# A change to a kernel

A Trainium2 kernel in raw Bass. Each change is traced through the code before it is run; then its result is given, and at the end why.

## The inputs

From the reference program:

~~~python
kernel_name = 'mk_sandwich_d1_jaxref_r2_9c4913'
~~~

The reference program's inputs, by name, type and shape:

~~~text
L0_attn_x: float32 [4, 2048, 512]
L0_attn_Wq: float32 [512, 512]
L0_attn_Wk: float32 [512, 512]
L0_attn_Wv: float32 [512, 512]
L0_attn_Wg: float32 [512, 512]
L0_attn_Wb: float32 [512, 512]
L0_attn_Wa: float32 [16, 512]
L0_attn_dt_bias: float32 [16]
L0_attn_A_log: float32 [16]
L0_attn_norm_w: float32 [32]
L0_attn_Wo: float32 [512, 512]
L0_attn_bo: float32 [512]
L0_ffn_col_emb: float32 [16, 512]
L0_ffn_gate_w1: float32 [512, 256]
L0_ffn_gate_b1: float32 [256]
L0_ffn_gate_w2: float32 [256, 16]
L0_ffn_gate_b2: float32 [16]
L0_ffn_W_cols: float32 [16, 512, 128]
L0_ffn_b_cols: float32 [16, 128]
L0_ffn_proj_w: float32 [2048, 512]
L0_ffn_proj_b: float32 [512]
L0_ffn_ln_g: float32 [512]
L0_ffn_ln_b: float32 [512]
~~~

## The kernel

This version passes the check below. Parts that the changes do not touch are left out, as marked.

~~~python
import math
from contextlib import ExitStack
import concourse.bass as bass
from concourse import mybir
F32 = mybir.dt.float32
I32 = mybir.dt.int32
U32 = mybir.dt.uint32
ALU = mybir.AluOpType
ACT = mybir.ActivationFunctionType
AX = mybir.AxisListType
B, L, D = 4, 2048, 512
H, DH = 16, 32
P = 128
KD = D // P
HP = P // DH
T = 64
NT = L // T
BL = P // T
TB = B // BL
BT = B * T
C = DH
NC = T // C
CS = C // 2
G = KD * B
NP = 5
E, N = 16, 128
HID = 256
ROWS = B * L
XSW = D + 4
SHARE = ROWS + 2 * P
PADROW = E // 2 * SHARE
MQ = 4
NM = -(-(ROWS // P + E - 1) // MQ) * MQ
RSQRT_GUESS = float(0x5f3759df)
NEG = -1.0e30
WID = [CS - 1 - s for s in range(CS - 1)]
# ... lines 37 to 40 left out
GU = G // 2
NW = 3
TURNS = [("pair", 0, 1, i) for i in range(len(PACKS))] + [
    ("xT", 0), ("xT", 1), ("qk", 0), ("rms", 0), ("alpha",), ("qk", 1), ("rms", 1), ("ss", 0)] + [
    ("pair", 1, 0, i) for i in range(len(PACKS))] + [
    ("wo", 0), ("wo", 1), ("qk", 2), ("ss", 1), ("G", 0), ("G", 1), ("qk", 3)] + [
    ("pair", 1, 1, i) for i in range(len(PACKS))] + [
    ("ss", 2), ("gate", 0), ("ss", 3), ("gate", 1), ("beta", 0), ("xfT", 0), ("xfT", 1), ("beta", 1), ("hid",)] + [
    ("pair", 0, 0, i) for i in range(len(PACKS))] + [
    ("v", 0), ("logits",), ("v", 1), ("rank",)]
BANK = {use: n % NW for n, use in enumerate(TURNS)}
class Chain:
    def __init__(self, eng, sem):
        self.eng, self.sem, self.n = eng, sem, 0
    def __call__(self, ins, behind=0):
        self.n += 1
        ins.then_inc(self.sem, 1)
        self.eng.wait_ge(self.sem, self.n - behind)
    def restart(self):
        self.eng.sem_inc(self.sem, -self.n)
        self.n = 0
def sandwich_kernel(nc, x, w_in, wa, dt_bias, a_log, norm_w, wo, bo, col_emb, gw1, gb1, gw2, gb2,
                    w_cols, b_cols, proj_w, proj_b, ln_g, ln_b,
                    c_sq, c_sel, c_mask, c_iota, c_pad, c_tok, c_row, c_col, out, xs_dram):
    with ExitStack() as ctx:
        def sb(name, shape, dt=F32):
            return ctx.enter_context(nc.sbuf_tensor(name, shape, dt))
        def ps(name, shape):
            return ctx.enter_context(nc.psum_tensor(name, shape, F32))
        def sem(name):
            return ctx.enter_context(nc.semaphore(name))
        squares = sb("squares", [P, 5, P])
        ident, blk1, ucum, ustrict, ones = (squares[:, i, :] for i in range(5))
# ... lines 74 to 76 left out
        w_sb = sb("w_sb", [P, KD, NP * D])
        wa_sb = sb("wa_sb", [P, KD, H])
        dtb = sb("dtb", [P, H])
        neg_a = sb("neg_a", [P, H])
        nw = sb("nw", [P, 1])
        wo_sb = sb("wo_sb", [P, KD, D])
        bo_sb = sb("bo_sb", [P, D])
        gw1_sb = sb("gw1_sb", [P, KD, HID])
        gb1_sb = sb("gb1_sb", [P, HID // P])
        gw2_sb = sb("gw2_sb", [P, HID // P, E])
        gb2_sb = sb("gb2_sb", [P, E])
        ceT = sb("ceT", [P, KD, E])
# ... lines 89 to 94 stand in the diff
        stats = sb("stats", [P, TB, 6])
        mv = sb("mv", [P, TB, 2])
        ve = sb("ve", [P, TB])
        rstd = sb("rstd", [P, TB])
        nt1 = sb("nt1", [P, TB])
        nmr = sb("nmr", [P, TB])
        x_rstd = sb("x_rstd", [P, TB])
        x_nmr = sb("x_nmr", [P, TB])
        alog = sb("alog", [P, 4, TB * H])
        la = sb("la", [P, TB, H])
# ... lines 105 to 109 left out
        qr = [sb(f"qr{n}", [P, GU * T]) for n in range(2)]
# ... lines 111 to 115 left out
        A = [sb(f"A{c}", [P, G, 2, C]) for c in range(NC)]
# ... lines 117 to 126 left out
        y = sb("y", [P, TB, D])
        x1 = sb("x1", [P, TB, D])
# ... lines 129 to 135 left out
        slot = sb("slot", [P, TB], I32)
# ... lines 137 to 142 left out
        xfT = xn[:].rearrange("p b d -> p (b d)").rearrange("p (k t) -> p k t", k=KD)
# ... lines 144 to 152 left out
        def side_by_side(flat, at, n, width):
            return [flat[:, at + i * width:at + (i + 1) * width] for i in range(n)]
        wc = [a.rearrange("p (k n) -> p k n", k=KD) for a in side_by_side(w_flat, 0, MQ, D)]
        pw = side_by_side(w_flat, MQ * D, MQ, D)
        pb_sb, lg_sb, lb_sb = side_by_side(w_flat, 2 * MQ * D, 3, D)
        xs = side_by_side(w_flat, (2 * MQ + 3) * D, MQ, XSW)
        pad = w_flat[:, (2 * MQ + 3) * D + MQ * XSW:(2 * MQ + 3) * D + (MQ + 1) * XSW]
        xsb = [a[:, n * D:(n + 1) * D] for a in (vT_flat, beta_flat) for n in range(2)]
        ya = [a[:, n * D:(n + 1) * D] for a in (eg_flat, dec_flat) for n in range(2)]
        z = side_by_side(sel_flat, 0, MQ, D)
# ... lines 163 to 179 stand in the diff
        uq = ps("uq", [P, G, C])
        su = ps("su", [P, G, DH])
        kkq_flat = kkq[:].rearrange("p g a t -> p (g a t)")
        m_tp = [w[:] for w in work[0:2]]
        m_hp = [a[:].rearrange("p g t -> p (g t)")[:, 0:P] for a in (uk, uq)]
        m_yp = [kkq_flat[:, n * D:(n + 1) * D] for n in range(2)]
        loaded = sem("loaded")
        dve_step, act_step, pool_step = sem("dve_step"), sem("act_step"), sem("pool_step")
        names = """x_loaded xt_free xres_loaded x1_free x1_ready store_done
            x_norm_ready norm_ready xn_ready xT_full xT_ready alpha_full la_e_ready la_l_ready la_ready lax_ready
            G_full g_copied gT_ready diff_ready dec_ready eg_ready
            qk_full q_sq_ready ss_full q_r_ready qraw_free kq_free kq_ready_pe kq_ready_p
            v_full beta_full gate_full vb_ready beta_ready vb_free gate_ready sg_free
            pair_full pr_copied pr_ready pairs_free kkq_full kkq_free A_ready kt_ready kd_ready kqd_ready
            uk_full uq_free corr_full delT_ready S_ready S_ready_p su_full Sd_ready o_full
            o_sq_ready rms_full o_r_ready ctx_raw o_copied ctx_ready wo_full zn_ready y_ready
# ... lines 196 to 202 stand in the diff
        work_free = [sem(f"work{i}_free") for i in range(NW)]
        def bank(*use):
            return work[BANK[use]][:]
        def bank_free(*use):
            return work_free[BANK[use]]
        def unit(a, hp):
            return a[:, hp * GU:(hp + 1) * GU]
        def flat(a):
            return a.rearrange("p g t -> p (g t)")
        def per_chunk(a):
            return a.rearrange("p (g c t) -> p g c t", g=GU, c=NC)
        block = ctx.enter_context(nc.Block())
# ... lines 215 to 217 left out
        loads = [
            (squares[:], c_sq), (sel[:], c_sel), (mask[:], c_mask), (iota[:], c_iota), (tok0[:], c_tok), (krow[:], c_row), (col[:], c_col),
# ... lines 220 to 230 left out
        def _(sp):
            for dst, src in loads:
                sp.dma_start(dst, src).then_inc(loaded, 16)
            def load_tokens(i):
                sp.wait_ge(s["xt_free"], 1)
                sp.sem_inc(s["xt_free"], -1)
                for bl in range(BL):
                    sp.dma_start(xt[bl * T:(bl + 1) * T], x_v[bl, bass.ds(i, 1)].rearrange("i t b d -> (i t) b d"))\
                        .then_inc(s["x_loaded"], 16)
            def add_and_store(i):
                sp.wait_ge(s["x1_free"], 1)
                sp.sem_inc(s["x1_free"], -1)
                for bl in range(BL):
                    sp.dma_start(x1[bl * T:(bl + 1) * T], x_v[bl, bass.ds(i, 1)].rearrange("i t b d -> (i t) b d"))\
                        .then_inc(s["xres_loaded"], 16)
                sp.wait_ge(s["x1_ready"], 1)
                sp.sem_inc(s["x1_ready"], -1)
                for bl in range(BL):
                    sp.dma_start(out_v[bl, bass.ds(i, 1)].rearrange("i t b d -> (i t) b d"), x1[bl * T:(bl + 1) * T])\
                        .then_inc(s["store_done"], 16)
                sp.wait_ge(s["store_done"], 16 * BL)
                sp.sem_inc(s["store_done"], -(16 * BL))
            load_tokens(0)
            load_tokens(1)
            with sp.Fori(0, NT - 2) as i:
# ... lines 256 to 260 left out
            sp.wait_ge(s["table_ready"], 1)
            sp.sem_inc(s["table_ready"], -1)
            for dst, src in ((pad, c_pad), (pb_sb, proj_b.partition_broadcast(P)), (lg_sb, ln_g.partition_broadcast(P)),
                             (lb_sb, ln_b.partition_broadcast(P))):
                sp.dma_start(dst, src).then_inc(s["m_pad"], 16)
            sp.wait_ge(s["m_pad"], 64)
            sp.sem_inc(s["m_pad"], -64)
            for e in range(E):
                behind = nc.sync.value_load(cnt[0:1, e:e + 1], min_val=0, max_val=PADROW)
                sp.dma_start(xs_dram[bass.ds(behind, P)], pad).then_inc(s["m_pad"], 16)
            sp.dma_start(xs_dram[PADROW:PADROW + P], pad).then_inc(s["m_pad"], 16)
            sp.wait_ge(s["m_pad"], 16 * (E + 1))
            sp.sem_inc(s["m_pad"], -(16 * (E + 1)))
            sp.wait_ge(s["scat_done"], 16 * TB * NT)
            with sp.Fori(0, NM // MQ) as q:
                for u in range(MQ):
                    e_m = nc.sync.value_load(tab[0:1, 0, bass.ds(q * MQ + u, 1)], min_val=0, max_val=E - 1)
# ... lines 278 to 283 stand in the diff
                    sp.dma_start(wc[u], w_cols[bass.ds(e_m, 1)].rearrange("e (k p) n -> p (e k) n", p=P))\
                        .then_inc(m_wc[u], 16)
                    sp.dma_start(bc[:, u:u + 1], b_cols[bass.ds(e_m, 1)].rearrange("e n o -> (e n) o"))\
                        .then_inc(m_wc[u], 16)
                    sp.dma_start(pw[u], proj_w[bass.ds(e_m, 1)].rearrange("e n d -> (e n) d")).then_inc(m_wc[u], 16)
        @block.tensor
        def _(pe):
            def into(*use):
                pe.wait_ge(bank_free(*use), 1)
                pe.sem_inc(bank_free(*use), -1)
                return bank(*use)
            def project(name, j, hp, half):
# ... lines 296 to 298 left out
                for f in range(KD):
                    mm = pe.matmul(w[:, half * BT:(half + 1) * BT], w_sb[:, f, j * D + hg * P:j * D + (hg + 1) * P],
                                   xT[:, f, :], start=(f == 0), stop=(f == KD - 1))
                if half:
                    mm.then_inc(s[name + "_full"], 1)
# ... lines 304 to 308 left out
            def turn(name, src, n):
                w = into(name, n)
                for half in range(2):
                    f = 2 * n + half
                    for tb in range(TB):
                        mm = pe.transpose(w[:, half * BT + tb * P:half * BT + (tb + 1) * P], src[:, tb, f * P:(f + 1) * P], ident)
                mm.then_inc(s[name + "_full"], 1)
            def on_tiles(half, full, product):
                for g in range(half * GU, (half + 1) * GU):
                    for h in range(HP):
                        mm = product(g, slice(DH * h, DH * h + DH), slice(DH * h, DH * h + CS))
                if half and full:
                    mm.then_inc(s[full], 1)
# ... lines 322 to 327 left out
            def spread_pairs(c, j, i):
                w = into("pair", c, j, i)
                o = 0
                for t0 in PACKS[i]:
                    n = G * WID[t0]
                    mm = pe.matmul(w[:, o:o + n], sel[:, j * CS + t0, :], A[c][:, :, 0, j * CS + t0 + 1:(j + 1) * CS],
                                   start=(o == 0), stop=True, skip_group_check=True)
                    o += n
                mm.then_inc(s["pair_full"], 1)
# ... lines 337 to 368 left out
            def log_alpha(tb):
                w = bank("alpha") if tb else into("alpha")
                for f in range(KD):
                    mm = pe.matmul(w[:, tb * H:(tb + 1) * H], xT[:, f, tb * P:(tb + 1) * P], wa_sb[:, f, :],
                                   start=(f == 0), stop=(f == KD - 1))
                if tb == TB - 1:
                    mm.then_inc(s["alpha_full"], 1)
            def decays(hp):
                w = into("G", hp)
                for half in range(2):
                    hg = 2 * hp + half
                    for tb in range(TB):
                        mm = pe.matmul(w[:, half * BT + tb * P:half * BT + (tb + 1) * P],
                                       lax[:, tb, hg * HP:(hg + 1) * HP, :].rearrange("p h e -> p (h e)"), ucum,
                                       start=True, stop=True)
                mm.then_inc(s["G_full"], 1)
# ... lines 385 to 389 left out
            def output_projection(tb):
                w = into("wo", tb)
                for hg in range(KD):
                    mm = pe.matmul(w, flat(ctxT[:, hg * B + tb * BL:hg * B + (tb + 1) * BL, :]), wo_sb[:, hg, :],
                                   start=(hg == 0), stop=(hg == KD - 1))
                mm.then_inc(s["wo_full"], 1)
            def gate_hidden():
                w = into("hid")
                for n in range(HID // P):
                    for f in range(KD):
                        mm = pe.matmul(w[:, n * BT:(n + 1) * BT], gw1_sb[:, f, n * P:(n + 1) * P], xfT[:, f, :],
                                       start=(f == 0), stop=(f == KD - 1))
                mm.then_inc(s["hid_full"], 1)
            def gate_logits(tb):
# ... lines 404 to 407 left out
                tok = slice(tb * P, (tb + 1) * P)
                for f in range(KD):
                    pe.matmul(w[:, tb * 2 * E:tb * 2 * E + E], xfT[:, f, tok], ceT[:, f, :],
                              start=(f == 0), stop=(f == KD - 1))
                for n in range(HID // P):
                    mm = pe.matmul(w[:, tb * 2 * E + E:(tb + 1) * 2 * E], hT[:, n, tok], gw2_sb[:, n, :],
                                   start=(n == 0), stop=(n == HID // P - 1))
                if tb == TB - 1:
                    mm.then_inc(s["logits_full"], 1)
            def ranks():
# ... lines 418 to 425 left out
                for tb in range(TB):
                    mm = pe.matmul(w[:, TB * E:(TB + 1) * E], ones, oh[:, tb, :], start=False, stop=(tb == TB - 1),
                                   skip_group_check=True)
                mm.then_inc(s["rank_full"], 1)
# ... lines 430 to 574 left out
            pe.wait_ge(loaded, ALL)
            pe.wait_ge(s["ce_n"], 1)
            pe.sem_inc(s["ce_n"], -1)
            for k in range(KD):
                mm = pe.transpose(work[0][:, k * E:(k + 1) * E], ce[:, k * P:(k + 1) * P], ident[0:E, 0:E])
            mm.then_inc(s["ce_T"], 1)
            step(1, False, False, True)
            step(0, True, False, True)
            with pe.Fori(0, NT // 2 - 1):
                step(1, True, True, True)
                step(0, True, True, True)
# ... lines 586 to 619 stand in the diff
            def load_ln_exp():
                nc.scalar.preload_act_table_set("natural_log_exp_and_others")
            def norm_tokens(dst, src, r, nm, ready):
                for tb in range(TB):
                    link(nc.scalar.activation(dst[:, tb, 0:D], src[:, tb, :], ACT.Identity,
                                              scale=r[:, tb:tb + 1], bias=nm[:, tb:tb + 1]))
                    act.sem_inc(ready, 1)
            def copy_pairs(c, j):
                act.wait_ge(s["pairs_free"], 1)
                act.sem_inc(s["pairs_free"], -1)
                for i, pack in enumerate(PACKS):
# ... lines 631 to 633 left out
                    link(nc.scalar.activation(pairs[j][:, OFF[pack[0]]:OFF[pack[0]] + n], bank("pair", c, j, i)[:, 0:n], ACT.Copy))
                    act.sem_inc(bank_free("pair", c, j, i), 1)
                act.sem_inc(s["pr_copied"], 1)
            def copy_outputs(c):
                act.wait_ge(s["o_full"], 1)
                act.sem_inc(s["o_full"], -1)
                link(nc.scalar.activation(oT[:, :, c * C:(c + 1) * C], uq[:], ACT.Copy))
                act.sem_inc(s["uq_free"], 1)
            def copy_turned(name, dst, ready, n):
                act.wait_ge(s[name + "_full"], 1)
                act.sem_inc(s[name + "_full"], -1)
                link(nc.scalar.activation(dst[:, 2 * n:2 * n + 2, :].rearrange("p k t -> p (k t)"), bank(name, n), ACT.Copy))
                act.sem_inc(bank_free(name, n), 1)
                act.sem_inc(ready, 1)
            def copy_and_square(n):
# ... lines 649 to 652 left out
                link(nc.scalar.activation(qraw[n % 2][:], bank("qk", n), ACT.Copy))
# ... lines 654 to 656 left out
            def inverse_norm(n):
                r = qr[n % 2][:]
# ... lines 659 to 662 left out
                nc.scalar.activation(r, r, ACT.Exp, scale=-0.5, **({"bias": lnq[:]} if n < 2 else {}))\
                    .then_inc(s["q_r_ready"], 1)
            def copy_decays(hp, p_next):
# ... lines 666 to 668 left out
                link(nc.scalar.activation(gsb[hp], w, ACT.Copy))
# ... lines 670 to 681 left out
            def inverse_rms(hp):
                r = qr[hp][:]
                act.wait_ge(s["rms_full"], 1)
                act.sem_inc(s["rms_full"], -1)
                link(nc.scalar.activation(r, bank("rms", hp), ACT.Ln, scale=1.0 / DH, bias=eps6[:]))
# ... lines 687 to 692 left out
            def copy_values(hp):
                act.wait_ge(s["v_full"], 1)
                act.sem_inc(s["v_full"], -1)
                link(nc.scalar.activation(flat(unit(vT, hp)), bank("v", hp), ACT.Copy))
                act.sem_inc(bank_free("v", hp), 1)
            def step(p, chain, after, ahead):
# ... lines 699 to 716 left out
                if ahead:
# ... lines 718 to 720 left out
                    nc.scalar.activation(alog[:, 3, :], alog[:, 2, :], ACT.Ln, bias=1.0).then_inc(s["la_l_ready"], 1)
# ... lines 722 to 756 left out
                if after:
# ... lines 758 to 761 left out
                    for tb in range(TB):
                        link(nc.scalar.activation(junk[:, tb, :], xfw[:, tb, 0:D], ACT.Square, accum_out=ssq[:, tb:tb + 1]))
# ... lines 764 to 780 left out
                if after:
                    act.wait_ge(s["hid_full"], 1)
                    act.sem_inc(s["hid_full"], -1)
                    for n in range(HID // P):
                        link(nc.scalar.activation(hT[:, n, :], bank("hid")[:, n * BT:(n + 1) * BT], ACT.Gelu, bias=gb1_sb[:, n:n + 1]))
# ... lines 786 to 807 left out
            link(nc.scalar.activation(neg_a[:], neg_a[:], ACT.Exp))
            act.sem_inc(s["setup_a"], 1)
            link(nc.scalar.activation(junk[0:E, 0, :], ce, ACT.Square, accum_out=ce_s[:, 0:1]))
            act.sem_inc(s["ce_sq"], 1)
            link.restart()
            step(1, False, False, True)
            step(0, True, False, True)
            with act.Fori(0, NT // 2 - 1):
                step(1, True, True, True)
                step(0, True, True, True)
# ... lines 818 to 837 stand in the diff
            link = Chain(pool, pool_step)
            def decay_state(p, c):
                pool.wait_ge(s["S_ready_p"], 1)
                pool.sem_inc(s["S_ready_p"], -1)
                nc.gpsimd.tensor_tensor(Sd[:], S[:], eg_end[p][:, :, c:c + 1].to_broadcast([P, G, DH]), ALU.mult)\
                    .then_inc(s["Sd_ready"], 1)
            def decay_k_and_q(c):
                link(nc.gpsimd.tensor_tensor(kqd[c][:], kq[:, :, c], eg[:, :, c * C:(c + 1) * C].unsqueeze(2).to_broadcast([P, G, 2, C]),
                                             ALU.mult))
                pool.sem_inc(s["kqd_ready"], 1)
            def pairs_times_beta(c, j):
                pool.wait_ge(s["pr_copied"], 1)
                pool.sem_inc(s["pr_copied"], -1)
                for t0 in range(CS - 1):
                    a = pairs[j][:, OFF[t0]:OFF[t0] + G * WID[t0]].rearrange("p (g t) -> p g t", g=G)
                    t = c * C + j * CS + t0 + 1
                    ins = nc.gpsimd.tensor_tensor(a, a, beta[:, :, t:t + WID[t0]], ALU.mult)
                ins.then_inc(s["pr_ready"], 1)
            def step(p, chain, after, ahead, added):
                if chain:
# ... lines 858 to 863 left out
                    for c in range(NC):
                        link(nc.gpsimd.tensor_tensor(kd[c][:], kd[c][:], dec[:, :, c * C + C - 1:c * C + C].to_broadcast([P, G, C]),
                                                     ALU.mult))
                        pool.sem_inc(s["kd_ready"], 1)
                if ahead:
                    pool.wait_ge(s["la_ready"], 1)
                    pool.sem_inc(s["la_ready"], -1)
                    nc.gpsimd.tensor_copy(lax, la[:].unsqueeze(3).to_broadcast([P, TB, H, DH])).then_inc(s["lax_ready"], 1)
                if after:
                    for hp in range(2):
                        pool.wait_ge(s["o_copied"], 1)
                        pool.sem_inc(s["o_copied"], -1)
                        nc.gpsimd.tensor_tensor(unit(ctxT, hp), unit(ctxT, hp), unit(silu[1 - p], hp), ALU.mult)\
# ... lines 877 to 879 left out
                if after:
                    pool.wait_ge(s["xres_loaded"], 16 * BL)
                    pool.sem_inc(s["xres_loaded"], -(16 * BL))
                    for tb in range(TB):
                        pool.wait_ge(s["zn_ready"], 1)
                        pool.sem_inc(s["zn_ready"], -1)
                        link(nc.gpsimd.tensor_tensor(x1[:, tb, :], x1[:, tb, :], y[:, tb, :], ALU.add))
                    pool.sem_inc(s["y_ready"], 1)
                    pool.sem_inc(s["x1_ready"], 1)
                if ahead:
                    for hp in range(2):
# ... lines 891 to 893 left out
                        link(nc.gpsimd.tensor_tensor(d, gsb[hp], gT[hp], ALU.subtract))
                        dt = d.rearrange("p (n t) -> p n t", t=C)
                        link(nc.gpsimd.tensor_tensor(dt, dt, mask[:].unsqueeze(1).to_broadcast([P, GU * NC, C]), ALU.add))
# ... lines 897 to 906 left out
                    pool.wait_ge(s["beta_ready"], 2)
                    pool.sem_inc(s["beta_ready"], -2)
                    pairs_times_beta(0, 0)
                if after:
                    pool.wait_ge(s["slot_ready"], 1)
                    pool.sem_inc(s["slot_ready"], -1)
                    for tb in range(TB):
                        nc.gpsimd.indirect_dma_start(
                            xs_dram, bass.IndirectOffsetOnAxis(ap=slot[:, tb:tb + 1].bitcast(U32), axis=0),
                            xfw[:, tb, :], None).then_inc(s["scat_done"], 16)
# ... lines 917 to 922 stand in the diff
            pool.sem_inc(s["base_ready"], 1)
            for n in ("xt_free", "x1_free", "kkq_free", "uq_free", "sg_free", "S_ready_p"):
                pool.sem_inc(s[n], 1)
            for f in work_free:
                pool.sem_inc(f, 1)
            for n in ("pairs_free", "qraw_free"):
                pool.sem_inc(s[n], 2)
            link.restart()
            ROW = 16 * TB
            step(1, False, False, True, None)
            step(0, True, False, True, None)
            with pool.Fori(0, NT // 2 - 1) as i:
                step(1, True, True, True, i * (2 * ROW) + ROW)
                step(0, True, True, True, i * (2 * ROW) + 2 * ROW)
            step(1, True, True, False, (NT - 1) * ROW)
            step(0, False, True, False, NT * ROW)
# ... lines 939 to 968 stand in the diff
            link = Chain(dve, dve_step)
            v = nc.vector
            turns = (slice(0, G // 2), slice(G // 2, G))
            def rsqrt(r, var, t):
                link(v.tensor_scalar(r.bitcast(I32), var.bitcast(I32), -0.5, RSQRT_GUESS, ALU.mult, ALU.add))
                for _ in range(3):
                    link(v.tensor_tensor(t, r, r, ALU.mult))
                    link(v.scalar_tensor_tensor(t, t, -0.5, var, ALU.mult, ALU.mult))
                    link(v.scalar_tensor_tensor(r, t, 1.5, r, ALU.add, ALU.mult))
            def token_stats(src, tb):
                link(v.bn_stats(stats[:, tb, :], src[:, tb, :]))
                link(v.bn_aggr(mv[:, tb, :], stats[:, tb, :]))
            def token_norm(r, nm, ready):
                link(v.tensor_scalar(ve[:], mv[:, :, 1], 1e-5, None, ALU.add))
                rsqrt(r[:], ve[:], nt1[:])
                link(v.scalar_tensor_tensor(nm[:], mv[:, :, 0], -1.0, r[:], ALU.mult, ALU.mult))
# ... lines 985 to 991 left out
            def decay_products(c):
                dve.wait_ge(s["kkq_full"], 1)
                dve.sem_inc(s["kkq_full"], -1)
                link(v.tensor_tensor(A[c][:], kkq[:], dec[:, :, c * C:(c + 1) * C].unsqueeze(2).to_broadcast([P, G, 2, C]), ALU.mult))
                dve.sem_inc(s["kkq_free"], 1)
                dve.sem_inc(s["A_ready"], 1)
            def solve_half(c, j):
                h = slice(j * CS, (j + 1) * CS)
                th = slice(c * C + j * CS, c * C + (j + 1) * CS)
                for g in turns:
                    link(v.tensor_tensor(Ut[:, g], vT[:, g, th], uk[:, g, h], ALU.subtract), behind=1)
                for g in turns:
                    link(v.tensor_tensor(U[:, g, h], Ut[:, g], beta[:, g, th], ALU.mult), behind=1)
# ... lines 1005 to 1009 left out
                for t0 in range(CS - 1):
                    n, at = WID[t0], j * CS + t0
                    pr = pairs[j][:, OFF[t0]:OFF[t0] + G * n].rearrange("p (g t) -> p g t", g=G)
                    for g in turns:
                        link(v.tensor_tensor(Ut[:, g, 0:n], pr[:, g], U[:, g, at:at + 1].to_broadcast([P, G // 2, n]),
                                             ALU.mult), behind=1)
                    for g in turns:
                        link(v.tensor_tensor(U[:, g, at + 1:at + 1 + n], U[:, g, at + 1:at + 1 + n], Ut[:, g, 0:n],
                                             ALU.subtract), behind=1)
# ... lines 1019 to 1022 left out
            def add_to_state():
# ... lines 1024 to 1027 left out
                link(v.tensor_tensor(S[:], Sd[:], su[:], ALU.add))
                dve.sem_inc(s["S_ready"], 1)
                dve.sem_inc(s["S_ready_p"], 1)
            def scale(n):
# ... lines 1032 to 1034 left out
                link(v.tensor_tensor(unit(kq, hp)[:, :, :, 1 - j, :], per_chunk(qraw[n % 2][:]), per_chunk(qr[n % 2][:]), ALU.mult))
# ... lines 1036 to 1038 left out
            def alpha_argument():
                dve.wait_ge(s["alpha_full"], 1)
                dve.sem_inc(s["alpha_full"], -1)
                link(v.tensor_tensor(alog[:, 0, :].rearrange("p (b h) -> p b h", b=TB),
                                     bank("alpha")[:, 0:TB * H].rearrange("p (b h) -> p b h", b=TB),
                                     dtb[:].unsqueeze(1).to_broadcast([P, TB, H]), ALU.add))
                dve.sem_inc(bank_free("alpha"), 1)
                link(v.scalar_tensor_tensor(alog[:, 1, :], alog[:, 0, :], -1.0, alog[:, 0, :], ALU.mult, ALU.max))
                dve.sem_inc(s["la_e_ready"], 1)
            def log_alpha():
                dve.wait_ge(s["la_l_ready"], 1)
                dve.sem_inc(s["la_l_ready"], -1)
                link(v.scalar_tensor_tensor(alog[:, 1, :], alog[:, 0, :], 0.0, alog[:, 3, :], ALU.max, ALU.add))
                link(v.tensor_tensor(la[:], alog[:, 1, :].rearrange("p (b h) -> p b h", b=TB),
                                     neg_a[:].unsqueeze(1).to_broadcast([P, TB, H]), ALU.mult))
                dve.sem_inc(s["la_ready"], 1)
            def normed_outputs(hp):
                dve.wait_ge(s["o_r_ready"], 1)
                dve.sem_inc(s["o_r_ready"], -1)
                link(v.scalar_tensor_tensor(flat(unit(ctxT, hp)), flat(unit(oT, hp)), nw[:], qr[hp][:], ALU.mult, ALU.mult))
                dve.sem_inc(s["ctx_raw"], 1)
                dve.sem_inc(s["o_copied"], 1)
            def choose_columns():
# ... lines 1062 to 1064 left out
                link(v.tensor_tensor(lt[:, 1], lw[:, :, 1, :], gb2_sb[:].unsqueeze(1).to_broadcast([P, TB, E]), ALU.add))
                dve.sem_inc(s["lg_ready"], 1)
                link(v.tensor_tensor(lt[:, 0], lw[:, :, 0, :], rstd[:].unsqueeze(2).to_broadcast([P, TB, E]), ALU.mult))
# ... lines 1068 to 1070 left out
                link(v.tensor_scalar(lt[:, 1], lt[:, 1], 0.5, 0.5, ALU.mult, ALU.add))
                link(v.tensor_tensor(lt[:, 0], lt[:, 0], lt[:, 1], ALU.add))
                link(v.tensor_reduce(l1[:, 0, :], lt[:, 0], AX.X, ALU.max))
                link(v.tensor_tensor(lt[:, 2], lt[:, 0], l1[:, 0, :].unsqueeze(2).to_broadcast([P, TB, E]), ALU.subtract))
                dve.sem_inc(s["d_ready"], 1)
                link(v.tensor_scalar(lt[:, 4], lt[:, 2], 0.0, -float(E), ALU.is_ge, ALU.mult))
                link(v.tensor_tensor(lt[:, 4], lt[:, 4], iota[:].unsqueeze(1).to_broadcast([P, TB, E]), ALU.add))
                link(v.tensor_reduce(l1[:, 1, :], lt[:, 4], AX.X, ALU.min))
                link(v.tensor_tensor(oh[:], lt[:, 4], l1[:, 1, :].unsqueeze(2).to_broadcast([P, TB, E]), ALU.is_equal))
# ... lines 1080 to 1082 left out
                link(v.tensor_reduce(l1[:, 2, :], lt[:, 3], AX.X, ALU.add))
                link(v.reciprocal(xfw[:, :, D], l1[:, 2, :]))
                link(v.tensor_copy(xfw[:, :, D + 1], tokf[:]))
                link(v.tensor_scalar(tokf[:], tokf[:], float(T), None, ALU.add))
                link(v.memset(xfw[:, :, D + 2:XSW], 0.0))
            def rows_of_tokens():
# ... lines 1089 to 1091 left out
                link(v.tensor_tensor(lt[:, 5], w[:, 0:TB * E].rearrange("p (b e) -> p b e", b=TB),
                                     base[:].unsqueeze(1).to_broadcast([P, TB, E]), ALU.add))
                link(v.tensor_tensor(base[:], base[:], w[:, TB * E:(TB + 1) * E], ALU.add))
                dve.sem_inc(bank_free("rank"), 1)
                link(v.tensor_tensor(lt[:, 5], lt[:, 5], col[:, 1, :].unsqueeze(1).to_broadcast([P, TB, E]), ALU.mult))
                link(v.tensor_tensor(lt[:, 5], lt[:, 5], col[:, 0, :].unsqueeze(1).to_broadcast([P, TB, E]), ALU.add))
                link(v.tensor_tensor(lt[:, 5], lt[:, 5], oh[:], ALU.mult))
                link(v.tensor_reduce(slotf[:], lt[:, 5], AX.X, ALU.add))
                link(v.tensor_copy(slot[:], slotf[:]))
                dve.sem_inc(s["slot_ready"], 1)
            def step(p, chain, after, ahead):
# ... lines 1103 to 1128 left out
                if after:
                    for tb in range(TB):
                        dve.wait_ge(s["wo_full"], 1)
                        dve.sem_inc(s["wo_full"], -1)
                        link(v.tensor_tensor(y[:, tb, :], bank("wo", tb), bo_sb[:], ALU.add))
# ... lines 1134 to 1156 left out
                if ahead:
                    scale(2)
                    scale(3)
                    for hp in range(2):
                        dve.wait_ge(s["gate_ready"], 1)
                        dve.sem_inc(s["gate_ready"], -1)
                        link(v.tensor_tensor(flat(unit(silu[1 - p], hp)), bank("gate", hp), sg[:], ALU.mult))
# ... lines 1164 to 1174 left out
                if after:
# ... lines 1176 to 1178 left out
                    rsqrt(rstd[:], ve[:], nt1[:])
# ... lines 1180 to 1187 left out
            link(v.memset(lnq[:], -0.5 * math.log(DH)))
# ... lines 1189 to 1191 left out
            link(v.tensor_scalar(neg_a[:], neg_a[:], -1.0, None, ALU.mult))
# ... lines 1193 to 1195 left out
            rsqrt(ce_s[:, 2:3], ce_s[:, 1:2], ce_s[:, 3:4])
            link(v.tensor_scalar(ce, ce, ce_s[:, 2:3], None, ALU.mult))
# ... lines 1198 to 1200 left out
            link(v.tensor_copy(ceT[:].rearrange("p k e -> p (k e)"), work[0][:, 0:KD * E]))
            dve.wait_ge(s["base_ready"], 1)
            dve.sem_inc(s["base_ready"], -1)
            link(v.tensor_copy(tokf[:], tok0[:]))
            next_tokens_norm()
            link.restart()
            step(1, False, False, True)
            step(0, True, False, True)
            with dve.Fori(0, NT // 2 - 1):
                step(1, True, True, True)
                step(0, True, True, True)
# ... lines 1212 to 1218 stand in the diff
            link(v.tensor_reduce(tb[:, 0, :], tb2[:], AX.X, ALU.add))
            link(v.tensor_copy(tb[:, 1, :], tb[:, 0, :]))
            for e in range(1, E):
                link(v.tensor_tensor(tb[:, 1, e:e + 1], tb[:, 1, e:e + 1], tb[:, 1, e - 1:e], ALU.add))
            link(v.tensor_tensor(tb2[:], tb[:, 1, :].unsqueeze(2).to_broadcast([P, E, P]),
                                 krow[:].unsqueeze(1).to_broadcast([P, E, P]), ALU.is_le))
            link(v.tensor_reduce(tabf[:, 1, :], tb2[:].rearrange("p e m -> p m e"), AX.X, ALU.add))
            for n, step in ((2, tb[:, 0, :]), (3, col[:, 3, :]), (4, col[:, 4, :])):
                link(v.tensor_tensor(tb3[:], tb2[:], step.unsqueeze(2).to_broadcast([P, E, P]), ALU.mult))
                link(v.tensor_reduce(tabf[:, n, :], tb3[:].rearrange("p e m -> p m e"), AX.X, ALU.add))
            link(v.tensor_tensor(tabf[:, 2, :], krow[:], tabf[:, 2, :], ALU.subtract))
            link(v.tensor_scalar(tabf[:, 4, :], tabf[:, 4, :], 1.0, float(P), ALU.add, ALU.mult))
            link(v.tensor_tensor(tabf[:, 4, :], tabf[:, 4, :], tabf[:, 2, :], ALU.mult))
# ... lines 1232 to 1267 stand in the diff
    e = np.arange(E)
    front, sign = e // 2 * SHARE, 1 - 2 * (e % 2)
    first = np.where(e % 2, front + SHARE - 1, front)
    behind = np.where(e % 2, first + 1 - P, first)
    return np.stack([first, sign, behind, np.diff(behind, append=PADROW), np.diff(sign, append=0)])
def constants():
    import numpy as np
    p = np.arange(P)
    same = (p[:, None] // DH) == (p[None, :] // DH)
    squares = np.stack([np.eye(P), same, same & (p[:, None] <= p[None, :]), p[:, None] < p[None, :],
# ... lines 1278 to 1282 left out
    pad[:, D + 1] = 2 * ROWS
    tok = (np.arange(TB)[None, :] * BL + p[:, None] // T) * L + p[:, None] % T
    row = np.broadcast_to(p, (P, P))
    col = np.broadcast_to(column_rows(), (P, 5, E))
    return {n: np.ascontiguousarray(a, dtype=np.float32) for n, a in
            dict(c_sq=squares, c_sel=sel, c_mask=mask, c_iota=iota, c_pad=pad, c_tok=tok, c_row=row, c_col=col).items()}
def kernel(**inputs):
# ... lines 1290 to 1293 left out
    laid = {
# ... lines 1295 to 1299 left out
        "w_cols": a["ffn_W_cols"], "b_cols": a["ffn_b_cols"][:, :, None], "proj_w": a["ffn_proj_w"].reshape(E, N, D),
# ... lines 1301 to 1304 left out
    for name, v in laid.items():
        arrays[f"in_{name}"] = v = np.ascontiguousarray(v)
        args[name] = nc.dram_tensor(f"in_{name}", v.shape, mybir.dt.from_np(v.dtype), kind="ExternalInput").ap()
    out = nc.dram_tensor("out", (B, L, D), F32, kind="ExternalOutput").ap()
# ... lines 1309 to 1311 left out
~~~

## The check

Each version is built for the chip and then run in the instruction-level simulator with its race detector on. The run must end, and the outputs must be finite and agree with the reference within bounds. A version can fail by a data race, a semaphore race, a deadlock, NaN or inf, wrong values, a read of memory that it has not written, or a refusal by the build. The simulator fills memory that was never written with NaN and refuses most reads of bytes that still belong to an earlier tile. The race detector takes semaphore waits and drains, with what follows from them, as order. Queue order serves between TensorE's matmuls and transposes, except in the row-tile case below; on another engine it does not order a compute instruction's write after an earlier compute instruction's read, whatever the distance. It also counts as data races, when nothing orders them, two engines on one PSUM bank and 32-partition quadrant, reads included; two matmuls from different row tiles of one tiling mode into one bank and quadrant; and two Pool instructions in which different Q7 cores both read or both write the same 16 partitions, the cores being counted from each operand's start partition. A wait on an engine's compute instruction covers its earlier compute instructions. Most reads of SBUF or PSUM bytes last written under another tensor's name are refused, padding included.

## Change 1, to the kernel above

~~~diff
--- before.py
+++ after.py
@@ -89,6 +89,7 @@
         ce_s = sb("ce_s", [E, 4])
         eps6 = sb("eps6", [P, 1])
         lnq = sb("lnq", [P, 1])
+        minus_half = sb("minus_half", [P, 1])
         xt = sb("xt", [P, TB, D])
         xn = sb("xn", [P, TB, D])
         xT = sb("xT", [P, KD, BT])
@@ -163,17 +164,27 @@
         xsT = [a.rearrange("p (k t) -> p k t", k=KD) for a in side_by_side(kq_flat, 0, 2, D)]
         hm = side_by_side(kq_flat, 2 * D, 2, P)
         tb2, tb3 = (a.rearrange("p (e m) -> p e m", e=E) for a in side_by_side(sel_flat, 0, 2, E * P))
-        tb = sb("tb", [P, 10, E])
         krow = sb("krow", [P, P])
         col = sb("col", [P, 5, E])
-        tab = sb("tab", [P, 2, P], I32)
-        cnt = sb("cnt", [P, E], I32)
-        toki = sb("toki", [P, MQ], I32)
-        bc = sb("bc", [P, MQ])
-        mst = sb("mst", [P, 2, 6])
-        mmv = sb("mmv", [P, 2, 2])
-        ms = sb("ms", [P, 2, MQ, 2])
-        mt = sb("mt", [P, 3, 2])
+        at = 0
+        def in_qr(*shape, dt=F32):
+            nonlocal at
+            n = math.prod(shape)
+            a, at = qr[0][:, at:at + n], at + n
+            dims = {f"d{i}": d for i, d in enumerate(shape)}
+            names = " ".join(dims)
+            return a.bitcast(dt).rearrange(f"p ({names}) -> p {names}", **dims)
+        tb = in_qr(3, E)
+        tab = in_qr(2, P, dt=I32)
+        cnt = in_qr(E, dt=I32)
+        toki = in_qr(MQ, dt=I32)
+        bc = in_qr(MQ)
+        wtok = in_qr(MQ, 2)
+        mst = in_qr(2, 6)
+        ymv = in_qr(MQ, 2)
+        yr = in_qr(MQ)
+        zmv = in_qr(MQ, 2)
+        zr = in_qr(MQ)
         work = [ps(f"work{i}", [P, 512]) for i in range(NW)]
         kkq = ps("kkq", [P, G, 2, C])
         uk = ps("uk", [P, G, C])
@@ -196,7 +207,7 @@
             xf_ready xfT_full xfT_ready ss_ready hid_full h_ready logits_full lg_ready sig_ready d_ready e_ready
             oh_ready rank_full slot_ready scat_done
             ce_sq ce_n ce_T base_ready setup_v setup_a table_ready
-            m_xs_p m_xsb m_t m_t_free m_xsT m_h m_h_free m_hm m_y m_y_free m_n m_free m_wfree m_add m_pad
+            m_xs_p m_xsb m_t m_t_free m_xsT m_h m_h_free m_hm m_y m_y_free m_v m_r m_n m_free m_t_done m_wfree m_add m_pad
             """.split()
         s = {n: sem(n) for n in names}
         m_xs, m_wc = ([sem(f"{n}{u}") for u in range(MQ)] for n in ("m_xs", "m_wc"))
@@ -278,6 +289,8 @@
                     r_m = nc.sync.value_load(tab[0:1, 1, bass.ds(q * MQ + u, 1)], min_val=0, max_val=PADROW)
                     sp.wait_ge(s["m_free"], 1)
                     sp.sem_inc(s["m_free"], -1)
+                    sp.wait_ge(s["m_t_done"], 1)
+                    sp.sem_inc(s["m_t_done"], -1)
                     sp.dma_start(xs[u], xs_dram[bass.ds(r_m, P)]).then_inc(m_xs[u], 16)
                     sp.wait_ge(s["m_wfree"], 1)
                     sp.sem_inc(s["m_wfree"], -1)
@@ -586,34 +599,36 @@
             step(1, True, True, False)
             step(0, False, True, False)
             with pe.Fori(0, NM // MQ):
-                for pair in range(MQ // 2):
-                    tiles = (2 * pair, 2 * pair + 1)
-                    for u in tiles:
-                        pe.wait_ge(m_xs[u], 16)
-                        pe.sem_inc(m_xs[u], -16)
-                        pe.sem_inc(s["m_xs_p"], 1)
-                        pe.wait_ge(s["m_t_free"], 1)
-                        pe.sem_inc(s["m_t_free"], -1)
-                        for f in range(KD):
-                            mm = pe.transpose(m_tp[u % 2][:, f * P:(f + 1) * P], xs[u][:, f * P:(f + 1) * P], ident)
-                        mm.then_inc(s["m_t"], 1)
-                    for u in tiles:
-                        pe.wait_ge(m_wc[u], 48)
-                        pe.sem_inc(m_wc[u], -48)
-                        pe.wait_ge(s["m_xsT"], 1)
-                        pe.sem_inc(s["m_xsT"], -1)
-                        pe.wait_ge(s["m_h_free"], 1)
-                        pe.sem_inc(s["m_h_free"], -1)
-                        for f in range(KD):
-                            mm = pe.matmul(m_hp[u % 2], wc[u][:, f, :], xsT[u % 2][:, f, :],
-                                           start=(f == 0), stop=(f == KD - 1))
-                        mm.then_inc(s["m_h"], 1)
-                    for u in tiles:
-                        pe.wait_ge(s["m_hm"], 1)
-                        pe.sem_inc(s["m_hm"], -1)
-                        pe.wait_ge(s["m_y_free"], 1)
-                        pe.sem_inc(s["m_y_free"], -1)
-                        pe.matmul(m_yp[u % 2], hm[u % 2], pw[u], start=True, stop=True).then_inc(s["m_y"], 1)
+                def turn_rows(u):
+                    pe.wait_ge(m_xs[u], 16)
+                    pe.sem_inc(m_xs[u], -16)
+                    pe.sem_inc(s["m_xs_p"], 1)
+                    pe.wait_ge(s["m_t_free"], 1)
+                    pe.sem_inc(s["m_t_free"], -1)
+                    for f in range(KD):
+                        mm = pe.transpose(m_tp[u % 2][:, f * P:(f + 1) * P], xs[u][:, f * P:(f + 1) * P], ident)
+                    mm.then_inc(s["m_t"], 1)
+                def neurons(u):
+                    pe.wait_ge(m_wc[u], 48)
+                    pe.sem_inc(m_wc[u], -48)
+                    pe.wait_ge(s["m_xsT"], 1)
+                    pe.sem_inc(s["m_xsT"], -1)
+                    pe.wait_ge(s["m_h_free"], 1)
+                    pe.sem_inc(s["m_h_free"], -1)
+                    for f in range(KD):
+                        mm = pe.matmul(m_hp[u % 2], wc[u][:, f, :], xsT[u % 2][:, f, :],
+                                       start=(f == 0), stop=(f == KD - 1))
+                    mm.then_inc(s["m_h"], 1)
+                def columns_result(u):
+                    pe.wait_ge(s["m_hm"], 1)
+                    pe.sem_inc(s["m_hm"], -1)
+                    pe.wait_ge(s["m_y_free"], 1)
+                    pe.sem_inc(s["m_y_free"], -1)
+                    pe.matmul(m_yp[u % 2], hm[u % 2], pw[u], start=True, stop=True).then_inc(s["m_y"], 1)
+                for stage, u in ((turn_rows, 0), (turn_rows, 1), (neurons, 0), (neurons, 1), (turn_rows, 2), (columns_result, 0),
+                                 (turn_rows, 3), (columns_result, 1), (neurons, 2), (neurons, 3), (columns_result, 2),
+                                 (columns_result, 3)):
+                    stage(u)
         @block.scalar
         def _(act):
             link = Chain(act, act_step)
@@ -818,20 +833,22 @@
             step(1, True, True, False)
             step(0, False, True, False)
             with act.Fori(0, NM // MQ):
-                for pair in range(MQ // 2):
-                    tiles = (2 * pair, 2 * pair + 1)
-                    for u in tiles:
-                        act.wait_ge(s["m_t"], 1)
-                        act.sem_inc(s["m_t"], -1)
-                        link(nc.scalar.activation(xsT[u % 2].rearrange("p k t -> p (k t)"), m_tp[u % 2], ACT.Copy))
-                        act.sem_inc(s["m_t_free"], 1)
-                        act.sem_inc(s["m_xsT"], 1)
-                    for u in tiles:
-                        act.wait_ge(s["m_h"], 1)
-                        act.sem_inc(s["m_h"], -1)
-                        link(nc.scalar.activation(hm[u % 2], m_hp[u % 2], ACT.Gelu, bias=bc[:, u:u + 1]))
-                        act.sem_inc(s["m_h_free"], 1)
-                        act.sem_inc(s["m_hm"], 1)
+                def copy_turned_rows(u):
+                    act.wait_ge(s["m_t"], 1)
+                    act.sem_inc(s["m_t"], -1)
+                    act.sem_inc(s["m_t_done"], 1)
+                    link(nc.scalar.activation(xsT[u % 2].rearrange("p k t -> p (k t)"), m_tp[u % 2], ACT.Copy))
+                    act.sem_inc(s["m_t_free"], 1)
+                    act.sem_inc(s["m_xsT"], 1)
+                def activate(u):
+                    act.wait_ge(s["m_h"], 1)
+                    act.sem_inc(s["m_h"], -1)
+                    link(nc.scalar.activation(hm[u % 2], m_hp[u % 2], ACT.Gelu, bias=bc[:, u:u + 1]))
+                    act.sem_inc(s["m_h_free"], 1)
+                    act.sem_inc(s["m_hm"], 1)
+                for stage, u in ((copy_turned_rows, 0), (copy_turned_rows, 1), (activate, 0), (activate, 1),
+                                 (copy_turned_rows, 2), (copy_turned_rows, 3), (activate, 2), (activate, 3)):
+                    stage(u)
                 link.restart()
         @block.gpsimd
         def _(pool):
@@ -917,6 +934,7 @@
                     pool.wait_ge(s["scat_done"], added)
                 link.restart()
             pool.wait_ge(loaded, ALL)
+            link(nc.gpsimd.memset(minus_half[:], -0.5))
             link(nc.gpsimd.memset(S[:], 0.0))
             pool.sem_inc(s["S_ready"], 1)
             link(nc.gpsimd.memset(base[:], 0.0))
@@ -939,30 +957,43 @@
             def add_bias(u):
                 pool.wait_ge(s["m_xs_p"], 1)
                 pool.sem_inc(s["m_xs_p"], -1)
-                nc.gpsimd.tensor_tensor(xsb[u], xs[u][:, 0:D], pb_sb, ALU.add).then_inc(s["m_xsb"], 1)
-            def four_tiles(q, last):
+                link(nc.gpsimd.tensor_copy(wtok[:, u, :], xs[u][:, D:D + 2]))
+                link(nc.gpsimd.tensor_tensor(xsb[u], xs[u][:, 0:D], pb_sb, ALU.add))
+                pool.sem_inc(s["m_xsb"], 1)
+                pool.sem_inc(s["m_free"], 1)
+            def inverse_std(r, mv, pair, added=None):
+                two = slice(2 * pair, 2 * pair + 2)
+                link(nc.gpsimd.tensor_scalar(r[:, two], mv[:, two, 1], 1e-5, None, ALU.add))
+                if added is not None:
+                    pool.wait_ge(s["m_add"], added)
+                link(nc.gpsimd.tensor_tensor(r[:, two], r[:, two], minus_half[:].to_broadcast([P, 2]), ALU.pow))
+            def four_tiles(last, added):
+                for pair in range(MQ // 2):
+                    pool.wait_ge(s["m_v"], 1)
+                    pool.sem_inc(s["m_v"], -1)
+                    inverse_std(yr, ymv, pair)
+                    pool.sem_inc(s["m_r"], 1)
                 for pair in range(MQ // 2):
                     tiles = (2 * pair, 2 * pair + 1)
-                    if pair:
-                        pool.wait_ge(s["m_add"], q * (16 * MQ) + 32)
-                    if not (last and pair):
-                        for u in tiles:
-                            add_bias((u + 2) % MQ)
+                    pool.wait_ge(s["m_n"], 1)
+                    pool.sem_inc(s["m_n"], -1)
+                    inverse_std(zr, zmv, pair, None if added is None else added - 32 + 32 * pair)
+                    link(nc.gpsimd.tensor_copy(toki[:, tiles[0]:tiles[1] + 1], wtok[:, tiles[0]:tiles[1] + 1, 1]))
                     for u in tiles:
-                        pool.wait_ge(s["m_n"], 1)
-                        pool.sem_inc(s["m_n"], -1)
-                        link(nc.gpsimd.tensor_scalar(z[u], ya[u], ms[:, 0, u, 0:1], ms[:, 1, u, 0:1], ALU.mult, ALU.add))
-                        link(nc.gpsimd.tensor_copy(toki[:, u:u + 1], xs[u][:, D + 1:D + 2]))
-                        pool.sem_inc(s["m_free"], 1)
+                        link(nc.gpsimd.tensor_scalar(z[u], ya[u], zmv[:, u, 0:1], zr[:, u:u + 1], ALU.subtract, ALU.mult))
                         nc.gpsimd.indirect_dma_start(
                             out_rows, bass.IndirectOffsetOnAxis(ap=toki[:, u:u + 1].bitcast(U32), axis=0), z[u], None,
                             bounds_check=ROWS - 1, oob_is_err=False, compute_op=ALU.add).then_inc(s["m_add"], 16)
+                    if not last:
+                        for u in tiles:
+                            add_bias(u)
                 link.restart()
-            for u in range(2):
+            for u in range(MQ):
                 add_bias(u)
-            with pool.Fori(0, NM // MQ - 1) as q:
-                four_tiles(q, False)
-            four_tiles(NM // MQ - 1, True)
+            four_tiles(False, None)
+            with pool.Fori(0, NM // MQ - 2) as q:
+                four_tiles(False, q * (16 * MQ) + 16 * MQ)
+            four_tiles(True, (NM // MQ - 1) * (16 * MQ))
             pool.wait_ge(s["m_add"], 16 * NM)
         @block.vector
         def _(dve):
@@ -1212,7 +1243,7 @@
             step(1, True, True, False)
             step(0, False, True, False)
             link(v.tensor_tensor(tb[:, 2, :], base[:], col[:, 1, :], ALU.mult))
-            link(v.tensor_tensor(cnt[:], tb[:, 2, :], col[:, 2, :], ALU.add))
+            link(v.tensor_tensor(cnt, tb[:, 2, :], col[:, 2, :], ALU.add))
             link(v.tensor_scalar(tabf[:, 0, :], krow[:], float(P), None, ALU.mult))
             link(v.tensor_tensor(tb2[:], base[:].unsqueeze(2).to_broadcast([P, E, P]),
                                  tabf[:, 0, :].unsqueeze(1).to_broadcast([P, E, P]), ALU.is_gt))
@@ -1232,36 +1263,32 @@
             link(v.tensor_tensor(tab[:, 1, :], tabf[:, 3, :], tabf[:, 4, :], ALU.add))
             link(v.tensor_scalar(tab[:, 0, :], tabf[:, 1, :], float(E - 1), None, ALU.min))
             dve.sem_inc(s["table_ready"], 1)
-            for n, free in (("m_free", MQ), ("m_wfree", MQ), ("m_t_free", 2), ("m_h_free", 2), ("m_y_free", 2)):
+            for n, free in (("m_free", MQ), ("m_t_done", MQ), ("m_wfree", MQ), ("m_t_free", 2), ("m_h_free", 2), ("m_y_free", 2)):
                 dve.sem_inc(s[n], free)
             link.restart()
             with dve.Fori(0, NM // MQ):
-                def row_stats(u):
+                def row_stats(mv, u):
                     link(v.bn_stats(mst[:, u % 2], ya[u]))
-                    link(v.bn_aggr(mmv[:, u % 2], mst[:, u % 2]))
-                def row_rsqrt(r):
-                    link(v.tensor_scalar(mt[:, 0], mmv[:, :, 1], 1e-5, None, ALU.add))
-                    rsqrt(r, mt[:, 0], mt[:, 1])
+                    link(v.bn_aggr(mv[:, u], mst[:, u % 2]))
                 for pair in range(MQ // 2):
-                    tiles = (2 * pair, 2 * pair + 1)
-                    for u in tiles:
+                    for u in (2 * pair, 2 * pair + 1):
                         dve.wait_ge(s["m_xsb"], 1)
                         dve.sem_inc(s["m_xsb"], -1)
                         dve.wait_ge(s["m_y"], 1)
                         dve.sem_inc(s["m_y"], -1)
                         dve.sem_inc(s["m_wfree"], 1)
-                        link(v.scalar_tensor_tensor(ya[u], m_yp[u % 2], xs[u][:, D:D + 1], xsb[u], ALU.mult, ALU.add))
+                        link(v.scalar_tensor_tensor(ya[u], m_yp[u % 2], wtok[:, u, 0:1], xsb[u], ALU.mult, ALU.add))
                         dve.sem_inc(s["m_y_free"], 1)
-                        row_stats(u)
-                    row_rsqrt(mt[:, 2])
-                    for u in tiles:
-                        link(v.scalar_tensor_tensor(ya[u], ya[u], mmv[:, u % 2, 0:1], lg_sb, ALU.subtract, ALU.mult))
-                        link(v.scalar_tensor_tensor(ya[u], ya[u], mt[:, 2, u % 2:u % 2 + 1], lb_sb, ALU.mult, ALU.add))
-                        row_stats(u)
-                    r = ms[:, 0, 2 * pair:2 * pair + 2, 0]
-                    row_rsqrt(r)
-                    link(v.scalar_tensor_tensor(ms[:, 1, 2 * pair:2 * pair + 2, 0], mmv[:, :, 0], -1.0, r, ALU.mult, ALU.mult))
-                    dve.sem_inc(s["m_n"], 2)
+                        row_stats(ymv, u)
+                    dve.sem_inc(s["m_v"], 1)
+                for pair in range(MQ // 2):
+                    dve.wait_ge(s["m_r"], 1)
+                    dve.sem_inc(s["m_r"], -1)
+                    for u in (2 * pair, 2 * pair + 1):
+                        link(v.scalar_tensor_tensor(ya[u], ya[u], ymv[:, u, 0:1], lg_sb, ALU.subtract, ALU.mult))
+                        link(v.scalar_tensor_tensor(ya[u], ya[u], yr[:, u:u + 1], lb_sb, ALU.mult, ALU.add))
+                        row_stats(zmv, u)
+                    dve.sem_inc(s["m_n"], 1)
                 link.restart()
 def column_rows():
     import numpy as np
~~~

### Trace

1. Hunks in order.
 - `minus_half` [P,1] is added in SBUF.
 - `tb`, `tab`, `cnt`, `toki`, `bc` and `mst` move into `qr[0]`. `wtok`, `ymv`, `yr`, `zmv` and `zr` are new there; `mmv`, `ms` and `mt` go.
 - Semaphores `m_v`, `m_r` and `m_t_done` are added.
 - SP takes an `m_t_done` token before loading `xs[u]`.
 - The PE loop becomes twelve stages and the ACT loop eight; ACT increments `m_t_done`.
 - Pool writes `minus_half`, copies `wtok`, computes both inverse deviations with `ALU.pow`, and waits on `m_add` at new values.
 - DVE uses `cnt` as a view, initialises `m_t_done` to MQ, and splits its loop into two passes around `m_v` and `m_r`.

2. Does the carve fit, and does every view have an owner? Sizes are 48+256+16+4+4+8+12+8+4+8+4 = 372 words. `qr[0]` has GU*T = 8*64 = 512. The visible uses of `tb` reach index 2, so 3 rows suffice. All views belong to one tensor, so the name that last wrote each byte is consistent. The tables `tb`, `tab` and `cnt` are written by DVE after its last steps. The last printed reader of `qr[0]` is `normed_outputs(0)`, a linked DVE instruction, and ACT's writes come before it through `o_r_ready`. SP reads `tab` and writes `bc` only after `table_ready`; Pool's first `wtok` write follows SP's load through `m_xs[u]` and `m_xs_p`. ACT's squaring lines are left out, but the printed users close it.

3. Are the new Pool operands legal? `tensor_tensor(r, r, minus_half broadcast, ALU.pow)` has [P,2] SBUF operands, all starting at partition 0. `minus_half` is written by a linked memset before `link.restart()`. The base is variance plus 1e-5, so the power is finite. The Trainium skill does not say which ALU operations Pool accepts, so this keeps a small residual doubt. The two pointer scalars of `z[u]` are both fp32.

4. Can `xs[u]` be overwritten early? Its readers are the PE transposes and Pool's `add_bias`. ACT increments `m_t_done` after `act.wait_ge(s["m_t"], 1)`, which covers the transposes. Pool increments `m_free` after both linked reads. DVE now reads `wtok[:, u, 0:1]` and no longer `xs`. SP takes one of each token in order 0,1,2,3, starting from 4, so the fifth load needs tile 0's tokens. Closed.

5. PE against ACT. PE runs T0 T1 N0 N1 T2 C0 T3 C1 N2 N3 C2 C3; ACT runs copy0, copy1, act0, act1, copy2, copy3, act2, act3. T2 needs the third `m_t_free` token, from copy0. N2 needs the third `m_h_free`, from act0. copy2 overwrites `xsT[0]` after act0 waited on N0. act2 overwrites `hm[0]` after N2, which PE completes after C0, since matmuls complete in program order. C2 needs the third `m_y_free`, from DVE tile 0, which needs `m_xsb` and `m_y`. Pool's prologue needs four `m_xs_p`, so it needs T3; T3 needs C0, which waits on ACT and takes one of the two initial `m_y_free` tokens. No cycle. Banks: `m_tp` in work 0 and 1, `m_hp` in `uk` and `uq`, `m_yp` in the two banks of `kkq`, each handed over by its free token.

6. DVE against Pool. DVE signals `m_v` for pairs 0 and 1; Pool answers `m_r` twice; DVE signals `m_n` twice. Could DVE overwrite `ya[0]` in the next trip while Pool reads it for `z[0]`? DVE first waits on `m_xsb`, and Pool's next `add_bias(0)` comes after the linked `z[0]` and `z[1]`. Closed. `ymv` is protected by `m_r`, `yr` by the next `m_v`, `zmv` by the next `m_r`, and `wtok` and `xsb` by `m_n`, which follows DVE's last read.

7. Counts. NM = ceil((64+15)/4)*4 = 80, so there are 20 trips. Pool runs 1 + 18 + 1 `four_tiles`. `add_bias` runs 4 + 19*4 = 80 times. `link` carries the prologue's eight counts into the first `four_tiles`, whose restart subtracts them all. These close.

8. Does `m_add` protect `z[u]` and `toki`? Before the change, the wait stood at pair 1 with value `q * (16 * MQ) + 32`. At that point q*64+32 had been issued, so it required every scatter issued so far.
 Now the value is `added - 32 + 32 * pair`, with `added` = 64k on trip k. Trip 0 issues tiles 0 to 3, total 64, with no wait. Trip 1, pair 0 waits for 32 while 64 are issued. Trip 1, pair 1 waits for 64 while 96 are issued. Trip 10, pair 0 waits for 608 of 640; the last trip, k = 19, waits for 1184 of 1216, then 1216 of 1248.

9. Can other increments meet that wait? At trip 1, pair 0 the scatters of tiles 0, 1, 2 and 3 all increment `m_add`, and nothing between them waits. The value 32 is meant to name tiles 0 and 1, but 16 from tile 2 and 16 from tile 3, or part counts of all four, reach it too. The Trainium skill's DMA page says a shared semaphore with two DMAs in flight can reach the count before the earlier one has landed, and that placing both on one queue does not order them. After the wait Pool overwrites `toki[:, 0:2]` and `z[0]`, the source of scatter 0.
 Does another line order it? `m_n`, `m_v` and `m_xsb` all come from DVE or Pool and none from the scatter DMAs. SP does not look at `m_add`. The only exact wait is the final `pool.wait_ge(s["m_add"], 16 * NM)`. The question stays open to the failure.

10. Do the other shared DMA semaphores have this form? `m_xs[u]` has one load in flight per slot. `m_wc[u]` waits for 48, its whole set of three. `m_pad` waits for the entire issued count. Only `m_add` counts part of what is outstanding.

11. Weighing: the layout, the token handoffs and the two-pass split close. The fault is the partial count on `m_add`, present structurally from the second Pool trip on. It would be reported as a semaphore race, with the unordered rewrite of `z` and `toki` behind it. The doubt is whether scatters on one Pool queue are taken as completing in order, in which case the version would pass. The `pow` operand is a lesser risk. Forecast: a semaphore race at Pool's `m_add` wait.

Verdict before the run: it fails with a semaphore race (chance of passing: 36 in 100).

### Result

The version failed with a semaphore race.

~~~text
SemaphoreRace: Pool (I-7360) waits for semaphore $208 m_add >= 32, which can be met by Pool (I-7275) (incremented it to 16), Pool (I-7280) (incremented it to 32) and also by Pool (I-7309) (incremented it to 48), Pool (I-7314) (incremented it to 64): on hardware the wait may pass after either.
~~~

## Trying a fix

Step 9 found this fault. Pool (I-7360) is trip 1's pair 0 wait for `m_add` >= 32: I-7275 and I-7280 are meant to meet it, but I-7309 and I-7314 also can. Each pair needs its own count, so that a wait covers everything issued on it.

~~~diff
--- before.py
+++ after.py
@@ -208,5 +208,5 @@
             oh_ready rank_full slot_ready scat_done
             ce_sq ce_n ce_T base_ready setup_v setup_a table_ready
-            m_xs_p m_xsb m_t m_t_free m_xsT m_h m_h_free m_hm m_y m_y_free m_v m_r m_n m_free m_t_done m_wfree m_add m_pad
+            m_xs_p m_xsb m_t m_t_free m_xsT m_h m_h_free m_hm m_y m_y_free m_v m_r m_n m_free m_t_done m_wfree m_add0 m_add1 m_pad
             """.split()
         s = {n: sem(n) for n in names}
@@ -966,5 +966,5 @@
                 link(nc.gpsimd.tensor_scalar(r[:, two], mv[:, two, 1], 1e-5, None, ALU.add))
                 if added is not None:
-                    pool.wait_ge(s["m_add"], added)
+                    pool.wait_ge(s[f"m_add{pair}"], added)
                 link(nc.gpsimd.tensor_tensor(r[:, two], r[:, two], minus_half[:].to_broadcast([P, 2]), ALU.pow))
             def four_tiles(last, added):
@@ -978,5 +978,5 @@
                     pool.wait_ge(s["m_n"], 1)
                     pool.sem_inc(s["m_n"], -1)
-                    inverse_std(zr, zmv, pair, None if added is None else added - 32 + 32 * pair)
+                    inverse_std(zr, zmv, pair, added)
                     link(nc.gpsimd.tensor_copy(toki[:, tiles[0]:tiles[1] + 1], wtok[:, tiles[0]:tiles[1] + 1, 1]))
                     for u in tiles:
@@ -984,5 +984,5 @@
                         nc.gpsimd.indirect_dma_start(
                             out_rows, bass.IndirectOffsetOnAxis(ap=toki[:, u:u + 1].bitcast(U32), axis=0), z[u], None,
-                            bounds_check=ROWS - 1, oob_is_err=False, compute_op=ALU.add).then_inc(s["m_add"], 16)
+                            bounds_check=ROWS - 1, oob_is_err=False, compute_op=ALU.add).then_inc(s[f"m_add{pair}"], 16)
                     if not last:
                         for u in tiles:
@@ -993,7 +993,8 @@
             four_tiles(False, None)
             with pool.Fori(0, NM // MQ - 2) as q:
-                four_tiles(False, q * (16 * MQ) + 16 * MQ)
-            four_tiles(True, (NM // MQ - 1) * (16 * MQ))
-            pool.wait_ge(s["m_add"], 16 * NM)
+                four_tiles(False, q * 32 + 32)
+            four_tiles(True, (NM // MQ - 1) * 32)
+            for pair in range(MQ // 2):
+                pool.wait_ge(s[f"m_add{pair}"], 32 * (NM // MQ))
         @block.vector
         def _(dve):
~~~

On trip k each pair's semaphore has 32k issued, and the wait asks for 32k before `toki` and `z` are rewritten. Later increments on it are issued after that wait. The final waits ask for 640 each, 1280 together, as before. One more semaphore is needed. The other pair's scatters may still be in flight, but they read other tiles. The remaining risk is a fault that the race hid, such as the values of `ALU.pow` on Pool. Chance of passing: 85 in 100.

The patched version passed the check.

The run confirms that two scatter counts, each waited for in full, satisfy the check; the patched version was not run on a chip. The patch cures the fault: the four scatters of a trip may still overlap, and it costs one semaphore. "Each pair needs its own count" is too strong: one `m_add` with waits for all issued, 64k and then 64k + 32, would also be exact but keep less overlap.

## Why change 1 failed

The message names two increments, I-7309 and I-7314, that the wait for 32 did not count but that can meet it. Such an increment is safe when it is ordered after the wait, or after the increments that the wait counted. Neither held here. The Trainium skill's DMA page gives the hardware form: DMAs in flight on one semaphore can fill each other's count. Before the change the wait asked for everything issued.

A chip could be harmed (not run): eight engines done with all four scatters already meet the count while others still read `z[0]`.

The trace in hindsight. Steps 8 and 9 decided it, and their counts hold, up to 1184 and 1216 asked against 1216 and 1248 issued on the last trip. Step 9's "nothing between them waits" is too wide: Pool waits on `m_n` and on its linked instructions there, though not on a scatter.

The result settles step 11's doubt for the check: scatters on one Pool queue are not taken as completing in order. The patched version keeps `ALU.pow` on Pool, which settles step 3's doubt for build and simulator only. Step 2 leaned on left-out ACT lines for the last use of `qr[0]`; the pass supports it in the simulator.

To carry over. When a change moves a wait on a semaphore shared by several DMAs, compare its value with the total issued at that point. If more has been issued than the value asks for, the uncounted DMAs can meet it, unless they are ordered after the counted ones have completed. Otherwise wait for the whole total, or give each group that is reused separately its own semaphore and wait for all that was issued on it.
